# A change to a kernel

A Trainium2 kernel in raw Bass for eight cores. Each change is traced through the code before it is run; then its result is given, and at the end why.

## The inputs

The reference program's inputs, by name, type and shape, before any split over the cores:

~~~text
L0_attn_a_x: float32 [4, 2048, 256]
L0_attn_a_Wq: float32 [256, 256]
L0_attn_a_Wk: float32 [256, 256]
L0_attn_a_Wv: float32 [256, 256]
L0_attn_a_Wo: float32 [256, 256]
L0_attn_b_Wq: float32 [256, 256]
L0_attn_b_bq: float32 [256]
L0_attn_b_Wk: float32 [256, 256]
L0_attn_b_bk: float32 [256]
L0_attn_b_Wv: float32 [256, 256]
L0_attn_b_bv: float32 [256]
L0_ffn_W_r: float32 [256, 256]
L0_ffn_W_k: float32 [256, 256]
L0_ffn_W_v: float32 [256, 256]
L0_ffn_mu_r: float32 [256]
L0_ffn_mu_k: float32 [256]
~~~

## The kernel

This version passes the check below. Parts that the changes do not touch are left out, as marked.

~~~python
from collections import namedtuple
from contextlib import ExitStack
import concourse.bass as bass
from concourse import mybir
F32 = mybir.dt.float32
BF16 = mybir.dt.bfloat16
ALU = mybir.AluOpType
ACT = mybir.ActivationFunctionType
AX = mybir.AxisListType
P = 128
NCORES = 8
B, T, C = 4, 2048, 256
H, D = 16, 16
CH = C // P
BANK = 512
G = 4
HG = H // G
VW = 32
W = 64
# ... lines 20 to 22 left out
QW, SEG_TILES = 116, 5
QSEG = QW * SEG_TILES
L = 2 * QSEG
QT = 2 * SEG_TILES
QUARTER = T // 4
FAR_PART = T // 2 - QSEG
FAR_WIDTH, FAR_TILES = FAR_PART // 4, 4
FAR = 2 * FAR_PART
NK = FAR + L
# ... lines 32 to 50 stand in the diff
    return chunk.width * chunk.tiles
def wait_past(eng, semaphore, count):
    if count > 0:
        eng.wait_ge(semaphore, count)
def wait_last(eng, semaphores, n, each):
    for i, s in enumerate(semaphores):
        wait_past(eng, s, each * len(range(i, n, len(semaphores))))
def fill_values(eng, tiles):
# ... lines 59 to 74 stand in the diff
        return sum(it.on_vector for it in items[:n])
    seen, pairs = set(), []
    covered = set()
    for c, ch in enumerate(chunks):
# ... lines 79 to 84 left out
        return sum(len(p) for p in pairs_of[:c])
    def sb(name, shape, dt=F32):
        return memory.enter_context(nc.sbuf_tensor(f"{stage}_{name}", shape, dt))
    def sem(name):
        return ctx.enter_context(nc.semaphore(f"{stage}_{name}"))
    def psum(name, shape):
        return memory.enter_context(nc.psum_tensor(f"{stage}_{name}", shape, F32))
# ... lines 92 to 96 left out
        w_sb = [sb(f"w{n}_sb", [P, CH, C]) for n in "qkv"]
# ... lines 98 to 104 left out
    power = sb("power", [P, NJ])
    eps = sb("eps", [P, NJ])
# ... lines 107 to 115 stand in the diff
    if x_tiles is None:
        x_loaded = [sem(f"x_loaded{i}") for i in range(X_BUFFERS)]
    if not loaded:
        w_loaded = sem("w_loaded")
# ... lines 120 to 131 left out
    pool_rest_done = sem("pool_rest_done")
    dve_rest_done = sem("dve_rest_done")
    mid_done = sem("mid_done")
    pool_low_done = sem("pool_low_done")
    dve_low_done = sem("dve_low_done")
# ... lines 137 to 142 stand in the diff
            return xt[0:ch.width, c % X_BUFFERS, 0:ch.tiles]
        return x_tiles[0:ch.width, ch.start // QW:ch.start // QW + ch.tiles]
    def wait_stored(eng, chunks_stored, more=0):
        wait_last(eng, parts_stored, sum(it.chunk < chunks_stored for it in items) + more, 16)
    def sync(sp, loads_after):
        def load_x(c):
            ch = chunks[c]
            sp.dma_start(rows_of(c), x_rows[ch.start:ch.start + size(ch)].rearrange(
                "(j p) c -> p j c", p=ch.width)).then_inc(x_loaded[c % X_BUFFERS], 16)
# ... lines 152 to 159 stand in the diff
        for c, ch in enumerate(chunks):
            if x_tiles is None and c + X_BUFFERS < len(chunks):
                sp.wait_ge(xn_done, c + 1)
                load_x(c + X_BUFFERS)
            for i, it in enumerate(of_chunk[c], -len(of_chunk[c])):
                if it.on_vector:
                    sp.wait_ge(dve_low_done, on_dve(it.n) + 1)
                else:
# ... lines 168 to 174 stand in the diff
        ch = chunks[c]
        tiles = (slice(0, ch.width), c % 2, slice(0, ch.tiles))
# ... lines 177 to 182 left out
    def pool_first(gp, c):
# ... lines 184 to 211 stand in the diff
            dve.wait_ge(x_loaded[c % X_BUFFERS], 16 * (c // X_BUFFERS + 1))
# ... lines 213 to 223 left out
        ch = chunks[c]
# ... lines 225 to 231 left out
    def vector_first(dve, c):
# ... lines 233 to 236 left out
        statistics(dve, c)
# ... lines 238 to 243 stand in the diff
                    if items[it.n - 4].on_vector:
                        dve.wait_ge(dve_low_done, on_dve(it.n - 3))
# ... lines 246 to 252 left out
            own = [it for it in of_chunk[c] if it.on_vector]
# ... lines 254 to 260 stand in the diff
                    at = slice(part, part + rows)
                    op = dve.tensor_tensor(v_sb[at, slot, :, 0:D], pV[at, r % 2, a].rearrange("p (h d) -> p h d", d=D),
                                           v_bias[at].rearrange("p (h d) -> p h d", d=D), ALU.add)
                op.then_inc(v_done, 1)
            if c + 2 < len(chunks):
# ... lines 266 to 273 stand in the diff
            for h in range(CH):
# ... lines 275 to 277 left out
        def high(it):
# ... lines 279 to 285 stand in the diff
            if it.on_vector:
# ... lines 287 to 300 stand in the diff
                copy_T(c + 1)
            for it in its[1:]:
                mid(it)
    def tensor(pe):
# ... lines 305 to 314 left out
        if not loaded:
# ... lines 316 to 323 stand in the diff
                mm.then_inc(qk_ready, 1)
            if c + 1 < len(chunks):
                transpose(c + 1)
            for r in pairs_of[c]:
                wait_past(pe, v_done, r - 1)
                for a, (_, part, row, rows) in enumerate(pairs[r][1]):
                    for h in range(CH):
                        mm = pe.matmul(pV[part:part + rows, r % 2, a], xnT[:, h, row:row + rows], w_sb[2][:, h],
                                       start=(h == 0), stop=(h == CH - 1))
                mm.then_inc(v_ready, 1)
    def wait_psum_read(pe):
# ... lines 335 to 344 stand in the diff
KEY_TILES = [(i * FAR_WIDTH, FAR_WIDTH) for i in range(2 * FAR_TILES)] + [(FAR + i * QW, QW) for i in range(QT)]
FIRST_TILE = (2 * FAR_TILES, FAR_TILES, 0)
# ... lines 347 to 358 left out
UNITS = [u for n in range(len(TURNS)) for u in units_of(n)]
STARTS = [next(i for i, u in enumerate(UNITS) if u.turn == n) for n in range(len(TURNS))]
CHUNK_ENDS = [i for i, u in enumerate(UNITS) if u.last]
# ... lines 362 to 367 left out
        first = KEY_TILES[FIRST_TILE[s]][0]
        end = FAR_PART if s == EXTRA else FAR + (s * SEG_TILES + i + 1) * QW
        parts = -(-(end - first) // BANK)
# ... lines 371 to 377 left out
PIECES = [pieces_of(n) for n in range(len(TURNS))]
# ... lines 379 to 383 left out
    out, spent, done = [], 0, 0
    for u, cost in enumerate(unit_cost):
        rate = max([(needed[n] - spent) / sum(unit_cost[u:end + 1]) for n, end in due.items() if end >= u] + [0])
        target, first = spent + rate * cost, done
# ... lines 388 to 400 left out
    out, place = [], lead
    for at in range(steps):
# ... lines 403 to 409 left out
    flipped = bank[0:rows, 0:cols]
# ... lines 411 to 429 left out
def project_and_attend_full(nc, stage, consts, ident, identb, q_extra, k_extra, project_into, load_later, q_parts,
                            k_parts, v_sb, o_rows):
    with ExitStack() as ctx:
        def sb(name, shape, dt=F32):
            return ctx.enter_context(nc.sbuf_tensor(f"{stage}_{name}", shape, dt))
        def sem(name):
            return ctx.enter_context(nc.semaphore(f"{stage}_{name}"))
# ... lines 437 to 449 left out
        weights = sb("weights", [QW, len(LOCAL_TURNS), 2, ROWS])
# ... lines 451 to 454 left out
        flipped = sb("flipped", [ROWS, 2, QW])
# ... lines 456 to 462 left out
        q_local = sb("q_local", [FULL_ROWS, 2, H, QSEG], BF16)
        k_local = sb("k_local", [FULL_ROWS, H, NK - FAR_PART], BF16)
        pS = psum("pS", [P, 2, 2, BANK])
        pM = psum("pM", [P, RING_BANKS, BANK])
        pO = psum("pO", [P, BANK])
        ident_loaded = sem("ident_loaded")
# ... lines 469 to 475 stand in the diff
        maxes_set = sem("maxes_set")
        s_ready = sem("s_ready")
        p_ready = sem("p_ready")
        p_used = sem("p_used")
        ring_ready = sem("ring_ready")
        ring_read = sem("ring_read")
        negmax_done = sem("negmax_done")
        split_step = sem("split_step")
# ... lines 484 to 489 left out
        N_C, N_QK = 4, 7
# ... lines 491 to 507 stand in the diff
                            {STARTS[n] - MAX_STEPS + 1: [n] for n in range(1, len(TURNS))}, steps, lead)
# ... lines 509 to 515 left out
        def divided(i):
# ... lines 517 to 519 left out
            first = s * SEG_TILES + tile0
            out = o_rows[0:QW, first:first + tiles, g * HG * D:(g + 1) * HG * D].rearrange("p j (h d) -> p j h d", d=D)
# ... lines 522 to 532 stand in the diff
            eng.wait_ge(split_step, done + 2)
            eng.tensor_copy(max_parts[:, 1], max_rest[:, 0]).then_inc(split_step, 1)
            eng.wait_ge(split_step, done + 3)
            eng.tensor_tensor(max_rest[:, 1], max_rest[:, 0], max_parts[:, 1], ALU.subtract).then_inc(split_step, 1)
            eng.wait_ge(split_step, done + 4)
            eng.tensor_copy(max_parts[:, 2], max_rest[:, 1]).then_inc(split_step, 1)
# ... lines 539 to 579 stand in the diff
        @block.gpsimd
        def _(pool):
# ... lines 582 to 587 left out
            def merge(k, i, place):
# ... lines 589 to 601 left out
                pool.tensor_tensor(inv[:, 0:tiles], merged[:, 0:tiles, :, D:D + 1], power[:, 0:tiles], ALU.pow
# ... lines 603 to 624 stand in the diff
        def _(pe):
# ... lines 626 to 629 left out
            projection.wait_psum_read(pe)
# ... lines 631 to 644 stand in the diff
                                   start=False, stop=True)
                mm.then_inc(ring_ready, 1)
# ... lines 647 to 649 left out
            def turn_sums(bank, i):
                tiles = Q_CHUNKS[UNITS[CHUNK_ENDS[i]].chunk][1]
                pe.wait_ge(o_copied, i + 1)
# ... lines 653 to 659 stand in the diff
                if use.kind == "piece":
# ... lines 661 to 665 left out
                elif use.kind == "turn":
# ... lines 667 to 672 stand in the diff
                wait_past(pe, p_ready, 2 * (u - 1) + pair + 1)
                for a in range(2):
                    h = 2 * pair + a
                    mm = pe.matmul(pS[0:rows, pair, a, unit.lo:unit.width], keys(g * HG + h, key, rows),
                                   queries(s, g * HG + h, unit.start + unit.lo, unit.width - unit.lo),
                                   start=True, stop=not unit.diagonal)
                    if unit.diagonal:
                        mm = pe.matmul(pS[0:rows, pair, a, unit.lo:unit.lo + QW], identb[0:QW, 0:QW], mask_k[0:QW, 0:QW],
                                       start=False, stop=True)
                mm.then_inc(s_ready, 1)
# ... lines 683 to 698 left out
            for at, uses in enumerate(uses_at):
                pieces = [use for use in uses if use.kind == "piece"]
                if at < len(UNITS):
                    if at == 0:
                        for use in pieces[:EARLY]:
# ... lines 704 to 715 stand in the diff
                    values(at - 1)
# ... lines 717 to 743 left out
        def _(dve):
# ... lines 745 to 762 left out
            def weigh(bank, place, i):
# ... lines 764 to 774 left out
                if i == local_ends[-1]:
# ... lines 776 to 780 left out
                    dve.reciprocal(inv[:, 0:tiles], merged[:, 0:tiles, :, D:D + 1]).then_inc(last_step, 1)
                    dve.wait_ge(last_step, 2)
# ... lines 783 to 791 stand in the diff
                projection.vector_first(dve, c)
# ... lines 793 to 828 left out
        def sb(name, shape, dt=F32):
            return ctx.enter_context(nc.sbuf_tensor(f"{stage}_{name}", shape, dt))
        def sem(name):
            return ctx.enter_context(nc.semaphore(f"{stage}_{name}"))
# ... lines 833 to 852 left out
        pS = psum("pS", [P, 2, HG, 2 * P])
# ... lines 854 to 859 left out
        max_loaded = sem("max_loaded")
        s_ready = sem("s_ready")
        p_ready = sem("p_ready")
        o_ready = sem("o_ready")
        ring_ready = sem("ring_ready")
        ring_read = sem("ring_read")
        negmax_done = sem("negmax_done")
        split_step = sem("split_step")
        o_copied = sem("o_copied")
        inv_done = sem("inv_done")
        N_QK = 12
# ... lines 871 to 876 left out
        lead_pieces = sorted(BAND_PIECES, key=lambda p: p[1])
        first_late = next(i for i, (_, t) in enumerate(lead_pieces) if (t + 2) * P + W > LAST_CHUNK)
        lead = len(lead_pieces) + 1
# ... lines 880 to 921 left out
            def store_max(g):
                sp.wait_ge(split_step, 4 * g + 4)
                for s in range(3):
                    row = BAND_ROWS - 3 + s
                    sp.dma_start(q_op[row:row + 1, g * HG:(g + 1) * HG].rearrange("r h (t q) -> r (h t) q", q=P),
                                 max_parts[:, s]).then_inc(max_loaded, 16)
# ... lines 928 to 983 left out
            def scores(at, g, j):
                lo, hi = (P if j == 0 else 0), (P + LAST_Q if j == BT - 1 else 2 * P)
                edge = 0 if j == 0 else 2 if j == BT - 1 else 1
                wait_past(pe, p_ready, at - 1)
                for h in range(HG):
                    pe.matmul(pS[:, at % 2, h, lo:hi], identb[:], mask_k[:, edge, lo:hi], start=True, stop=False)
                    mm = pe.matmul(pS[:, at % 2, h, lo:hi], k_op[:, g * HG + h, j * P:(j + 1) * P],
                                   q_op[:, g * HG + h, (j - 1) * P + lo:(j - 1) * P + hi], start=False, stop=True)
                mm.then_inc(s_ready, 1)
# ... lines 993 to 1107 left out
def mix(nc, ctx, early, memory, stage, ident, x_tiles, o_rows, wo_sb, wr_sb, wk_sb, wv_sb, mu, out_rows, v_next):
    chunks = LOCAL_CHUNKS
    NC = len(chunks)
    def sb(name, shape, of=memory):
        return of.enter_context(nc.sbuf_tensor(f"{stage}_{name}", shape, F32))
    def sem(name):
        return ctx.enter_context(nc.semaphore(f"{stage}_{name}"))
# ... lines 1115 to 1129 left out
    xnT = sb("xnT", [P, CH, 1 + L])
# ... lines 1131 to 1165 left out
        first = chunks[c].start // QW
        return slice(first, first + chunks[c].tiles)
    pairs = [(c, n, ch.start // QW + 2 * n) for c, ch in enumerate(chunks) for n in range(ch.tiles // 2)]
    of_chunk = [[r for r, pair in enumerate(pairs) if pair[0] == c] for c in range(NC)]
    def pairs_before(c):
        return sum(len(rs) for rs in of_chunk[:c])
    def sync(sp):
        if out_rows is not None:
            for r, (c, n, tile) in enumerate(pairs):
                sp.wait_ge(x2_done, r + 1)
                sp.dma_start(out_rows[tile * QW:(tile + 2) * QW].rearrange("(j p) c -> p j c", p=QW),
                             x_tiles[0:QW, tile:tile + 2]).then_inc(x_stored, 16)
            sp.wait_ge(x_stored, 16 * len(pairs))
# ... lines 1179 to 1224 left out
        at = tiles_of(c)
# ... lines 1226 to 1236 left out
        at = tiles_of(c)
# ... lines 1238 to 1387 left out
    def wait_psum_read(pe):
        pe.wait_ge(xnT_done, 2 * NC)
        pe.wait_ge(gate_done, len(pairs))
        pe.wait_ge(prod_done, len(pairs))
    return Mix(sync, pool, residual, normal, vector, scalar, tensor, wait_rows, wait_psum_read)
# ... lines 1393 to 1399 stand in the diff
    with ExitStack() as ctx:
        def sb(name, shape, dt=F32, of=ctx):
# ... lines 1402 to 1410 stand in the diff
        wo_sb, wr_sb, wk_sb, wv_sb, *wb_sb = w_sb = [sb(f"{n}_sb", [P, CH, C]) for n in names]
# ... lines 1412 to 1414 left out
        mask_q = sb("mask_q", [P, 3, 2, 2 * P])
# ... lines 1416 to 1422 stand in the diff
            sp.dma_start(x_mid[:], x[FAR:NK].rearrange("(j p) c -> p j c", p=QW)).then_inc(loaded, 16)
# ... lines 1424 to 1437 left out
        def project_local(*memory):
# ... lines 1439 to 1444 stand in the diff
        v_band = sb("v_band", [P, BT, H, VW])
# ... lines 1446 to 1456 left out
    extra = 0 if inner else 1
    return np.concatenate([*far, *local, local[extra]]), extra
def constants(core):
# ... lines 1460 to 1462 left out
        parts = []
# ... lines 1464 to 1468 left out
    eye = np.eye(P, dtype=np.float32)
# ... lines 1470 to 1481 stand in the diff
    for i in range(3):
# ... lines 1483 to 1488 left out
        key = t * P - W + c
        return masked((c[None, :] >= p[:, None]) & (c[None, :] - p[:, None] <= P) & ((key >= 0) & (key < L))[None, :])
    def band_k(j):
        key = j * P - W + p
        valid = (c[None, :] >= p[:, None]) & (c[None, :] - p[:, None] <= P) & ((key >= 0) & (key < L))[:, None]
        return masked(valid)
    unmerged = np.zeros((QW, 2), np.float32)
# ... lines 1496 to 1501 stand in the diff
        "band_q": np.stack([np.stack([band_q(t), band_q(t + 1)], 1) for t in (0, 2, BT - 2)], 1).astype(np.float32),
# ... lines 1503 to 1513 left out
        return nc.dram_tensor(name, a.shape, _mybir.dt.from_np(a.dtype), kind="ExternalInput").ap()
# ... lines 1515 to 1525 left out
    consts = {n[6:]: given(n, a) for n, a in per_core[0].items() if n.startswith("const_")}
# ... lines 1527 to 1535 left out
~~~

## The check

Each version is built for the chip and then run in the instruction-level simulator with its race detector on. The run must end, and the outputs must be finite and agree with the reference within bounds. A version can fail by a data race, a semaphore race, a deadlock, NaN or inf, wrong values, a read of memory that it has not written, or a refusal by the build. The simulator fills memory that was never written with NaN and refuses most reads of bytes that still belong to an earlier tile.

## Change 1, to the kernel above

~~~diff
--- before.py
+++ after.py
@@ -32,19 +32,25 @@
 NT = NK + QSEG
 EXTRA = 2
 Chunk = namedtuple("Chunk", "start width tiles")
-Projection = namedtuple("Projection", "sync pool_first pool vector_first vector scalar tensor wait_stored wait_psum_read wait_done")
+Projection = namedtuple("Projection", "sync pool_first pool vector_first vector scalar tensor wait_stored wait_psum_read "
+                                      "wait_strips wait_computed wait_done")
 LOCAL_CHUNKS = [Chunk(0, QW, 2), Chunk(2 * QW, QW, 4), Chunk(6 * QW, QW, 4)]
-ALL_CHUNKS = [Chunk(NK, QW, 3), Chunk(NK + 3 * QW, QW, 2), Chunk(0, FAR_WIDTH, 4), Chunk(FAR_PART, FAR_WIDTH, 4),
+ALL_CHUNKS = [Chunk(NK, QW, 2), Chunk(NK + 2 * QW, QW, 3), Chunk(0, FAR_WIDTH, 4), Chunk(FAR_PART, FAR_WIDTH, 4),
               Chunk(FAR, QW, 3), Chunk(FAR + 3 * QW, QW, 2), Chunk(FAR + QSEG, QW, 3), Chunk(FAR + QSEG + 3 * QW, QW, 2)]
-EXTRA_CHUNKS = 3
+STRIP_CHUNKS = 3
+EARLY_SLOTS, APART_SLOTS = 9, 4
 Q_PART = [0, 0, 1, 1, 0, 2]
 K_PART = [0, 1, 0, 1, 2, 0]
 NPROD = len(Q_PART) * D
 Q_CHUNKS = [(0, 2), (2, 3)]
-STEPS = 3 * len(Q_CHUNKS)
+STEPS = 2 * len(Q_CHUNKS)
 NPOS = 3 * STEPS + 3
 FULL_ROWS = NPROD + NPOS + 3
 BAND_ROWS = NPROD + 3
+STRIP = P // HG
+STRIP_FIXED = D + len(Q_CHUNKS)
+STRIP_ROWS = STRIP_FIXED + 1
+Strips = namedtuple("Strips", "queries keys query_fixed key_fixed")
 def product_rows(s):
     return slice(s, NPROD, len(Q_PART))
 def size(chunk):
@@ -59,16 +65,23 @@
     eng.memset(tiles[:, :, :, D:D + 1], 1.0)
     return eng.memset(tiles[:, :, :, D + 1:VW], 0.0)
 def project(nc, ctx, memory, wait_rows, stage, ident, x_rows, x_tiles, weights, loaded, chunks, first_query, end_key, slots,
-            q_parts, k_parts, v_sb, v_tiles):
+            q_parts, k_parts, v_sb, v_tiles, kept_parts=None, strips=None):
     n_rows = max(ch.start + size(ch) for ch in chunks)
     Item = namedtuple("Item", "n chunk which half on_vector")
     items = []
+    Strip = namedtuple("Strip", "n chunk which group")
+    in_strips = []
     for c, ch in enumerate(chunks):
         which = [w for w, of in enumerate((ch.start >= first_query, ch.start < end_key)) if of]
+        if strips is not None and c < STRIP_CHUNKS:
+            in_strips += [Strip(len(in_strips) + g, c, which[0], g) for g in range(G)]
+            continue
         kinds = [(w, m) for m in range(CH) for w in which]
         for i, (which, m) in enumerate(kinds):
             items.append(Item(len(items), c, which, m, i == 3))
     of_chunk = [[it for it in items if it.chunk == c] for c in range(len(chunks))]
+    strips_of = [[st for st in in_strips if st.chunk == c] for c in range(len(chunks))]
+    query_strips = sum(st.which == 0 for st in in_strips)
     def on_pool(n):
         return sum(not it.on_vector for it in items[:n])
     def on_dve(n):
@@ -107,9 +120,17 @@
     rstd = sb("rstd", [P, 2, NJ])
     xn = sb("xn", [P, 2, NJ, C])
     xnT = sb("xnT", [P, CH, n_rows])
-    full = sb("full", [P, 4, BANK])
-    rest = sb("rest", [P, 4, BANK])
-    parts = sb("parts", [P, slots, 3, BANK], BF16)
+    columns = max(size(ch) for ch in chunks)
+    full = sb("full", [P, 4, columns])
+    rest = sb("rest", [P, 4, columns])
+    if kept_parts is None:
+        kept_parts = [sb("parts", [P, slots, 3, columns], BF16)]
+    parts = [tile[:, i] for tile in kept_parts for i in range(tile.shape[1])]
+    slots = len(parts)
+    if strips is not None:
+        w_strips = sb("w_strips", [P, 2, CH, G, HG, STRIP])
+        query_fixed = sb("query_fixed", [P, len(Q_CHUNKS), G])
+        key_fixed = sb("key_fixed", [P, FAR_PART])
     pT = psum("pT", [P, CH, BANK])
     pQK = psum("pQK", [P, 4, BANK])
     pV = psum("pV", [P, 2, 2, C])
@@ -137,6 +158,18 @@
     v_ready = sem("v_ready")
     v_done = sem("v_done")
     parts_stored = [sem(f"parts_stored{i}") for i in range(slots)]
+    if strips is not None:
+        fixed_loaded = sem("fixed_loaded")
+        w_strips_zero = sem("w_strips_zero")
+        w_strips_set = sem("w_strips_set")
+        strip_ready = sem("strip_ready")
+        query_strip_done = sem("query_strip_done")
+        key_strip_done = sem("key_strip_done")
+    def wait_strip(eng, n):
+        if n < query_strips:
+            eng.wait_ge(query_strip_done, n + 1)
+        else:
+            eng.wait_ge(key_strip_done, n - query_strips + 1)
     def rows_of(c):
         ch = chunks[c]
         if x_tiles is None:
@@ -152,8 +185,11 @@
         if x_tiles is None:
             load_x(0)
         if not loaded:
-            for w, src in zip((w_sb[1], w_sb[0], w_sb[2]), (weights[1], weights[0], weights[2])):
+            for w, src in zip(w_sb, weights):
                 sp.dma_start(w[:], src.rearrange("(h p) d -> p h d", p=P)).then_inc(w_loaded, 16)
+        if strips is not None:
+            sp.dma_start(query_fixed[:], strips.query_fixed).then_inc(fixed_loaded, 16)
+            sp.dma_start(key_fixed[:], strips.key_fixed).then_inc(fixed_loaded, 16)
         if x_tiles is None:
             for c in range(1, X_BUFFERS):
                 load_x(c)
@@ -168,7 +204,7 @@
                     sp.wait_ge(pool_low_done, on_pool(it.n) + 1)
                 dst, at = (q_parts, ch.start - first_query) if it.which == 0 else (k_parts, ch.start)
                 sp.dma_start(dst[:, it.half * P:(it.half + 1) * P, at:at + size(ch)].rearrange("s p t -> p s t"),
-                             parts[:, it.n % slots, :, 0:size(ch)]).then_inc(parts_stored[it.n % slots], 16)
+                             parts[it.n % slots][:, :, 0:size(ch)]).then_inc(parts_stored[it.n % slots], 16)
                 if (c, i) in loads_after:
                     loads_after[c, i]()
     def norm(gp, c):
@@ -184,28 +220,39 @@
         if c == 0:
             gp.memset(eps[:], EPS)
             gp.memset(power[:], -0.5).then_inc(const_set, 1)
+            if strips is not None:
+                gp.memset(w_strips[:], 0.0).then_inc(w_strips_zero, 1)
             gp.wait_ge(const_set, 1)
         norm(gp, c)
+        if c == 0 and strips is not None:
+            gp.wait_ge(w_loaded, 16 * len(w_sb))
+            gp.wait_ge(w_strips_zero, 1)
+            for w in range(2):
+                for h in range(CH):
+                    gp.tensor_copy(w_strips[:, w, h, :, :, 0:D], w_sb[w][:, h].rearrange("p (g j d) -> p g j d", g=G, d=D)
+                                   ).then_inc(w_strips_set, 1)
     def pool(gp):
         def take_high(it):
             cols = size(chunks[it.chunk])
             gp.wait_ge(high_done, it.n + 1)
             gp.tensor_tensor(rest[:, it.n % 4, 0:cols], full[:, it.n % 4, 0:cols],
-                             parts[:, it.n % slots, 0, 0:cols], ALU.subtract).then_inc(pool_rest_done, 1)
+                             parts[it.n % slots][:, 0, 0:cols], ALU.subtract).then_inc(pool_rest_done, 1)
         def take_mid(it):
             cols = size(chunks[it.chunk])
             gp.wait_ge(mid_done, it.n + 1)
-            gp.tensor_tensor(parts[:, it.n % slots, 2, 0:cols], rest[:, it.n % 4, 0:cols],
-                             parts[:, it.n % slots, 1, 0:cols], ALU.subtract).then_inc(pool_low_done, 1)
+            gp.tensor_tensor(parts[it.n % slots][:, 2, 0:cols], rest[:, it.n % 4, 0:cols],
+                             parts[it.n % slots][:, 1, 0:cols], ALU.subtract).then_inc(pool_low_done, 1)
         for c in range(len(chunks)):
             mine = [it for it in of_chunk[c] if not it.on_vector]
-            take_high(mine[0])
+            if mine:
+                take_high(mine[0])
             for i in range(1, len(mine)):
                 take_high(mine[i])
                 take_mid(mine[i - 1])
             if c + 2 < len(chunks):
                 norm(gp, c + 2)
-            take_mid(mine[-1])
+            if mine:
+                take_mid(mine[-1])
     def statistics(dve, c):
         ch = chunks[c]
         if x_tiles is None:
@@ -238,6 +285,12 @@
         normal(dve, c)
     def vector(dve):
         for c, ch in enumerate(chunks):
+            for st in strips_of[c]:
+                if st.which == 1:
+                    dve.wait_ge(fixed_loaded, 32)
+                    dve.wait_ge(strip_ready, st.n + 1)
+                    dve.tensor_tensor(strips.keys[:, st.group, ch.start:ch.start + size(ch)], pQK[:, st.n % 4, 0:size(ch)],
+                                      key_fixed[:, ch.start:ch.start + size(ch)], ALU.add).then_inc(key_strip_done, 1)
             for it in of_chunk[c]:
                 dve.wait_ge(qk_ready, it.n + 1)
                 if it.n >= 4:
@@ -254,7 +307,7 @@
             for it in own:
                 dve.wait_ge(high_done, it.n + 1)
                 dve.tensor_tensor(rest[:, it.n % 4, 0:size(ch)], full[:, it.n % 4, 0:size(ch)],
-                                  parts[:, it.n % slots, 0, 0:size(ch)], ALU.subtract).then_inc(dve_rest_done, 1)
+                                  parts[it.n % slots][:, 0, 0:size(ch)], ALU.subtract).then_inc(dve_rest_done, 1)
             for r in pairs_of[c]:
                 dve.wait_ge(v_ready, r + 1)
                 for a, (slot, part, _, rows) in enumerate(pairs[r][1]):
@@ -266,8 +319,8 @@
                 normal(dve, c + 2)
             for it in own:
                 dve.wait_ge(mid_done, it.n + 1)
-                dve.tensor_tensor(parts[:, it.n % slots, 2, 0:size(ch)], rest[:, it.n % 4, 0:size(ch)],
-                                  parts[:, it.n % slots, 1, 0:size(ch)], ALU.subtract).then_inc(dve_low_done, 1)
+                dve.tensor_tensor(parts[it.n % slots][:, 2, 0:size(ch)], rest[:, it.n % 4, 0:size(ch)],
+                                  parts[it.n % slots][:, 1, 0:size(ch)], ALU.subtract).then_inc(dve_low_done, 1)
     def scalar(act):
         def copy_T(c):
             ch = chunks[c]
@@ -279,7 +332,7 @@
             cols = size(chunks[it.chunk])
             act.wait_ge(full_done, it.n + 1)
             wait_past(act, parts_stored[it.n % slots], 16 * (it.n // slots))
-            act.activation(parts[:, it.n % slots, 0, 0:cols], full[:, it.n % 4, 0:cols], ACT.Copy
+            act.activation(parts[it.n % slots][:, 0, 0:cols], full[:, it.n % 4, 0:cols], ACT.Copy
                            ).then_inc(high_done, 1)
         def mid(it):
             cols = size(chunks[it.chunk])
@@ -287,14 +340,25 @@
                 act.wait_ge(dve_rest_done, on_dve(it.n) + 1)
             else:
                 act.wait_ge(pool_rest_done, on_pool(it.n) + 1)
-            act.activation(parts[:, it.n % slots, 1, 0:cols], rest[:, it.n % 4, 0:cols], ACT.Copy
+            act.activation(parts[it.n % slots][:, 1, 0:cols], rest[:, it.n % 4, 0:cols], ACT.Copy
                            ).then_inc(mid_done, 1)
+        def query_strip(st):
+            ch = chunks[st.chunk]
+            first = ch.start - chunks[0].start
+            act.wait_ge(fixed_loaded, 32)
+            act.wait_ge(strip_ready, st.n + 1)
+            act.activation(strips.queries[:, st.group, first:first + size(ch)], pQK[:, st.n % 4, 0:size(ch)], ACT.Identity,
+                           bias=query_fixed[:, st.chunk, st.group:st.group + 1], scale=0.25).then_inc(query_strip_done, 1)
         copy_T(0)
         for c in range(len(chunks)):
+            for st in strips_of[c]:
+                if st.which == 0:
+                    query_strip(st)
             its = of_chunk[c]
-            high(its[0])
-            high(its[1])
-            mid(its[0])
+            if its:
+                high(its[0])
+                high(its[1])
+                mid(its[0])
             for it in its[2:]:
                 high(it)
             if c + 1 < len(chunks):
@@ -316,8 +380,20 @@
             pe.wait_ge(w_loaded, 16 * len(w_sb))
         for c, ch in enumerate(chunks):
             pe.wait_ge(xnT_done, 2 * c + 2)
+            for st in strips_of[c]:
+                if st.n == 0:
+                    pe.wait_ge(w_strips_set, 2 * CH)
+                if st.n >= 4:
+                    wait_strip(pe, st.n - 4)
+                for h in range(CH):
+                    mm = pe.matmul(pQK[:, st.n % 4, 0:size(ch)],
+                                   w_strips[:, st.which, h, st.group].rearrange("p j d -> p (j d)"),
+                                   xnT[:, h, ch.start:ch.start + size(ch)], start=(h == 0), stop=(h == CH - 1))
+                mm.then_inc(strip_ready, 1)
             for it in of_chunk[c]:
                 wait_past(pe, full_done, it.n - 3)
+                if it.n < 4 and in_strips:
+                    wait_strip(pe, len(in_strips) - 4 + it.n)
                 for h in range(CH):
                     mm = pe.matmul(pQK[:, it.n % 4, 0:size(ch)], w_sb[it.which][:, h, it.half * P:(it.half + 1) * P],
                                    xnT[:, h, ch.start:ch.start + size(ch)], start=(h == 0), stop=(h == CH - 1))
@@ -335,10 +411,18 @@
         pe.wait_ge(xnT_done, 2 * len(chunks))
         pe.wait_ge(full_done, len(items))
         pe.wait_ge(v_done, len(pairs))
+    def wait_strips(eng):
+        wait_strip(eng, query_strips - 1)
+        wait_strip(eng, len(in_strips) - 1)
+    def wait_computed(eng):
+        eng.wait_ge(pool_low_done, on_pool(len(items)))
+        eng.wait_ge(dve_low_done, on_dve(len(items)))
+        eng.wait_ge(v_done, len(pairs))
     def wait_done(eng):
         wait_stored(eng, len(chunks))
         eng.wait_ge(v_done, len(pairs))
-    return Projection(sync, pool_first, pool, vector_first, vector, scalar, tensor, wait_stored, wait_psum_read, wait_done)
+    return Projection(sync, pool_first, pool, vector_first, vector, scalar, tensor, wait_stored, wait_psum_read, wait_strips,
+                      wait_computed, wait_done)
 Turn = namedtuple("Turn", "segment group")
 TURNS = [Turn(s, g) for s in (EXTRA, 1, 0) for g in range(G)]
 LOCAL_TURNS = [n for n, turn in enumerate(TURNS) if turn.segment != EXTRA]
@@ -469,7 +553,6 @@
         c_loaded = sem("c_loaded")
         later_loaded = sem("later_loaded")
         filled = sem("filled")
-        extra_loaded = [sem(f"extra_loaded{i}") for i in range(2)]
         k_loaded = [sem(f"k_loaded{i}") for i in range(2)]
         q_loaded = [[sem(f"q_loaded{s}{i}") for i in range(2)] for s in range(2)]
         max_loaded = sem("max_loaded")
@@ -491,17 +574,22 @@
         SPLIT_STEPS = 5
         FILL_SPLIT = 9
         HEADS = [(0, HG), (HG, H)]
-        def queries(s, h, first, width, rows=FULL_ROWS):
-            seg = q_extra[0:rows, 0] if s == EXTRA else q_local[0:rows, s]
-            return seg[:, h, first:first + width]
-        def keys(h, first, width, rows=FULL_ROWS):
-            return (k_extra[0:rows, h, first:first + width] if first < FAR_PART else
-                    k_local[0:rows, h, first - FAR_PART:first - FAR_PART + width])
+        def strip(h, maxima):
+            first = h % HG * STRIP
+            return slice(first, first + (STRIP_ROWS if maxima else STRIP_FIXED))
+        def queries(s, h, first, width, maxima=True):
+            if s == EXTRA:
+                return q_extra[strip(h, maxima), h // HG, first:first + width]
+            return q_local[0:FULL_ROWS if maxima else FULL_ROWS - 3, s, h, first:first + width]
+        def keys(h, first, width, maxima=True):
+            if first < FAR_PART:
+                return k_extra[strip(h, maxima), h // HG, first:first + width]
+            return k_local[0:FULL_ROWS if maxima else FULL_ROWS - 3, h, first - FAR_PART:first - FAR_PART + width]
         pS_banks = [pS[:, i // 2, i % 2] for i in range(4)]
         def lead_bank(i):
             i = i % LEAD_BANKS
             return pM[:, i] if i < RING_BANKS else pS_banks[i - RING_BANKS]
-        lead_pieces = sorted(PIECES[0], key=lambda p: p.head)
+        lead_pieces = PIECES[0]
         lead = len(lead_pieces) + 1
         steps = len(UNITS) + 2
         uses_at = ring_uses(dict(enumerate(spread_pieces())), {end + 2: [i] for i, end in enumerate(CHUNK_ENDS)},
@@ -522,11 +610,14 @@
             return out, merged[:, 0:tiles, :, 0:D], inv[:, 0:tiles].to_broadcast([QW, tiles, HG, D])
         finish_at = {STARTS[n] - MAX_STEPS: n for n in range(1, len(TURNS))}
         def splits_on_pool(n):
-            return 1 <= n < 2 * G
+            return n < 2 * G
+        def maxima_loaded(n):
+            return 16 * min(n, G) + 48 * max(n - G, 0)
         def split_maxima(eng, n, place):
             eng.wait_ge(ring_read, place + 1)
-            wait_past(eng, max_loaded, 48 * n)
-            done = SPLIT_STEPS * n
+            if n > G:
+                eng.wait_ge(max_loaded, maxima_loaded(n))
+            done = SPLIT_STEPS * (n - G)
             eng.tensor_copy(max_parts[:, 0], flipped[:, n % 2]).then_inc(split_step, 1)
             eng.wait_ge(split_step, done + 1)
             eng.tensor_tensor(max_rest[:, 0], flipped[:, n % 2], max_parts[:, 0], ALU.subtract).then_inc(split_step, 1)
@@ -539,41 +630,40 @@
         block = ctx.enter_context(nc.Block())
         @block.sync
         def _(sp):
-            def load_keys(dst, first, end, heads, signal):
+            def fix_keys(heads, signal):
                 lo, hi = heads
-                sp.dma_start(dst[NPROD:FULL_ROWS, lo:hi], consts["k_fixed"][:, first:end].rearrange(
-                    "r (a t) -> r a t", a=1).to_broadcast([NPOS + 3, hi - lo, end - first])).then_inc(signal, 16)
+                sp.dma_start(k_local[NPROD:FULL_ROWS, lo:hi], consts["k_fixed"][:, FAR_PART:NK].rearrange(
+                    "r (a t) -> r a t", a=1).to_broadcast([NPOS + 3, hi - lo, NK - FAR_PART])).then_inc(signal, 16)
+            def load_keys(heads, signal):
+                lo, hi = heads
                 for s in range(6):
-                    sp.dma_start(dst[product_rows(s), lo:hi], k_parts[K_PART[s], lo * D:hi * D, first:end].rearrange(
+                    sp.dma_start(k_local[product_rows(s), lo:hi], k_parts[K_PART[s], lo * D:hi * D, FAR_PART:NK].rearrange(
                         "(h d) t -> d h t", d=D)).then_inc(signal, 16)
-            def load_queries(dst, s, heads, signal):
+            def fix_queries(s, heads, signal):
                 lo, hi = heads
-                cols = slice(s * QSEG, (s + 1) * QSEG)
-                sp.dma_start(dst[NPROD:NPROD + NPOS, lo:hi], consts["q_fixed"][lo:hi, :, cols].rearrange(
-                    "h r t -> r h t")).then_inc(signal, 16)
+                sp.dma_start(q_local[NPROD:NPROD + NPOS, s, lo:hi], consts["q_fixed"][lo:hi, :, s * QSEG:(s + 1) * QSEG
+                    ].rearrange("h r t -> r h t")).then_inc(signal, 16)
+            def load_queries(s, heads, signal):
+                lo, hi = heads
                 for part in range(6):
-                    sp.dma_start(dst[product_rows(part), lo:hi], q_parts[Q_PART[part], lo * D:hi * D, cols].rearrange(
-                        "(h d) t -> d h t", d=D)).then_inc(signal, 16)
-            def load_extra_queries(i):
-                projection.wait_stored(sp, EXTRA_CHUNKS)
-                load_queries(q_extra[:, 0], EXTRA, HEADS[i], extra_loaded[i])
-            def load_extra_keys(i):
-                load_keys(k_extra, 0, FAR_PART, HEADS[i], extra_loaded[i])
+                    sp.dma_start(q_local[product_rows(part), s, lo:hi], q_parts[Q_PART[part], lo * D:hi * D,
+                        s * QSEG:(s + 1) * QSEG].rearrange("(h d) t -> d h t", d=D)).then_inc(signal, 16)
             def load_masks():
                 for dst, name in ((identb, "identb"), (mask_q, "mask_q"), (mask_k, "mask_k"), (unmerged, "unmerged")):
                     sp.dma_start(dst[:], consts[name]).then_inc(c_loaded, 16)
             sp.dma_start(ident[:], consts["ident"]).then_inc(ident_loaded, 16)
-            projection.sync(sp, {(0, -1): load_masks,
-                                 (EXTRA_CHUNKS, -1): lambda: load_extra_queries(0),
-                                 (EXTRA_CHUNKS + 1, -1): lambda: load_extra_keys(0),
-                                 (EXTRA_CHUNKS + 2, -1): lambda: load_extra_queries(1),
-                                 (EXTRA_CHUNKS + 3, -1): lambda: load_extra_keys(1)})
+            projection.sync(sp, {(STRIP_CHUNKS, -1): load_masks})
+            projection.wait_computed(sp)
+            for i in range(2):
+                fix_keys(HEADS[i], k_loaded[i])
+                fix_queries(1, HEADS[i], q_loaded[1][i])
             projection.wait_done(sp)
             for i in range(2):
-                load_keys(k_local, FAR_PART, NK, HEADS[i], k_loaded[i])
-                load_queries(q_local[:, 1], 1, HEADS[i], q_loaded[1][i])
+                load_keys(HEADS[i], k_loaded[i])
+                load_queries(1, HEADS[i], q_loaded[1][i])
             for i in range(2):
-                load_queries(q_local[:, 0], 0, HEADS[i], q_loaded[0][i])
+                fix_queries(0, HEADS[i], q_loaded[0][i])
+                load_queries(0, HEADS[i], q_loaded[0][i])
             sp.wait_ge(p_used, STARTS[G])
             loads = load_later(sp, later_loaded)
             sp.wait_ge(later_loaded, 16 * loads)
@@ -603,22 +693,25 @@
                                    ).then_inc(merge_done, 1)
                 pool.wait_ge(merge_done, 4 * k + 3)
                 pool.tensor_tensor(*divided(i), ALU.mult).then_inc(merge_done, 1)
-            def store_max(n):
+            def store_max(n, place):
                 s, g = TURNS[n]
-                pool.wait_ge(split_step, SPLIT_STEPS * (n + 1))
+                if s == EXTRA:
+                    pool.wait_ge(ring_read, place + 1)
+                    pool.dma_start(q_extra[STRIP_FIXED::STRIP, g].rearrange("r (t q) -> r t q", q=QW), flipped[:, n % 2]
+                                   ).then_inc(max_loaded, 16)
+                    return
+                pool.wait_ge(split_step, SPLIT_STEPS * (n - G + 1))
                 for part in range(3):
                     row = FULL_ROWS - 3 + part
-                    at = slice(row, row + 1)
-                    seg = q_extra[at, 0] if s == EXTRA else q_local[at, s]
-                    pool.dma_start(seg[:, g * HG:(g + 1) * HG].rearrange("r h (t q) -> r (h t) q", q=QW),
+                    pool.dma_start(q_local[row:row + 1, s, g * HG:(g + 1) * HG].rearrange("r h (t q) -> r (h t) q", q=QW),
                                    max_parts[:, part]).then_inc(max_loaded, 16)
-            store_max(0)
+            store_max(0, lead - 1)
             for uses in uses_at:
                 for use in uses:
                     if use.kind == "flip":
-                        if splits_on_pool(use.what):
+                        if use.what >= G and splits_on_pool(use.what):
                             split_maxima(pool, use.what, use.place)
-                        store_max(use.what)
+                        store_max(use.what, use.place)
                     elif use.kind == "turn" and use.what in local_ends:
                         merge(local_ends.index(use.what), use.what, use.place)
         @block.tensor
@@ -631,14 +724,14 @@
             def wait_loaded(s, first_group):
                 i = 0 if first_group else 1
                 if s == EXTRA:
-                    pe.wait_ge(extra_loaded[i], 2 * 16 * N_QK)
+                    projection.wait_strips(pe)
                 else:
                     pe.wait_ge(k_loaded[i], 16 * N_QK)
                     pe.wait_ge(q_loaded[s][i], 16 * N_QK)
             def piece_into(bank, p):
                 s, g = TURNS[p.turn]
-                h, rows = g * HG + p.head, FULL_ROWS - 3
-                mm = pe.matmul(bank[0:QW, 0:p.width], queries(s, h, p.tile * QW, QW, rows), keys(h, p.key, p.width, rows),
+                h = g * HG + p.head
+                mm = pe.matmul(bank[0:QW, 0:p.width], queries(s, h, p.tile * QW, QW, False), keys(h, p.key, p.width, False),
                                start=True, stop=not p.diagonal)
                 if p.diagonal:
                     mm = pe.matmul(bank[0:QW, p.width - QW:p.width], identb[0:QW, 0:QW], mask_q[0:QW, 0:QW],
@@ -653,7 +746,7 @@
                 for j in range(tiles):
                     mm = pe.transpose(bank[0:QW, j * P:(j + 1) * P], o_sb[:, j * QW:(j + 1) * QW], ident[:])
                 mm.then_inc(ring_ready, 1)
-            waited = {(EXTRA, True)}
+            waited = {(EXTRA, True), (EXTRA, False)}
             def use_ring(use):
                 wait_past(pe, ring_read, max(lead, use.place - RING_BANKS + 1))
                 bank = pM[:, use.place % RING_BANKS]
@@ -667,6 +760,15 @@
                     turn_sums(bank, use.what)
                 else:
                     flip_maxima(bank, use.what)
+            def scores_in_strips(u):
+                unit = UNITS[u]
+                g, (key, rows) = TURNS[unit.turn].group, KEY_TILES[unit.tile]
+                wait_past(pe, p_ready, 2 * u)
+                for h in range(HG):
+                    mm = pe.matmul(pS[0:rows, h // 2, h % 2, 0:unit.width], keys(g * HG + h, key, rows),
+                                   queries(EXTRA, g * HG + h, unit.start, unit.width), start=True, stop=True)
+                    if h % 2 == 1:
+                        mm.then_inc(s_ready, 1)
             def scores(u, pair):
                 unit = UNITS[u]
                 (s, g), (key, rows) = TURNS[unit.turn], KEY_TILES[unit.tile]
@@ -704,12 +806,17 @@
                             use_ring(use)
                         uses, pieces = uses[EARLY:], pieces[EARLY:]
                     if at in STARTS:
-                        pe.wait_ge(max_loaded, 48 * (UNITS[at].turn + 1))
+                        pe.wait_ge(max_loaded, maxima_loaded(UNITS[at].turn + 1))
                     cuts = [round(len(pieces) * f) for f in CUTS]
-                    scores(at, 0)
+                    in_strips = TURNS[UNITS[at].turn].segment == EXTRA
+                    if in_strips:
+                        scores_in_strips(at)
+                    else:
+                        scores(at, 0)
                     for use in pieces[:cuts[0]]:
                         use_ring(use)
-                    scores(at, 1)
+                    if not in_strips:
+                        scores(at, 1)
                     for use in pieces[cuts[0]:cuts[1]]:
                         use_ring(use)
                 if 1 <= at <= len(UNITS):
@@ -783,9 +890,12 @@
                     dve.tensor_tensor(*divided(i), ALU.mult)
             def take_maxima(bank, n, place):
                 dve.wait_ge(ring_ready, place + 1)
-                wait_past(dve, split_step, SPLIT_STEPS * (n - 1))
+                if n > G + 1:
+                    dve.wait_ge(split_step, SPLIT_STEPS * (n - 1 - G))
+                elif n > 1:
+                    dve.wait_ge(max_loaded, maxima_loaded(n - 1))
                 dve.tensor_copy(flipped[:, n % 2], bank[0:ROWS, 0:QW]).then_inc(ring_read, 1)
-                if not splits_on_pool(n):
+                if n >= G and not splits_on_pool(n):
                     split_maxima(dve, n, place)
             fill_values(dve, v_sb[:, 0:FILL_SPLIT]).then_inc(filled, 1)
             for c in range(2):
@@ -1393,7 +1503,7 @@
 def build(nc, ins, consts, out):
     def scratch(name, shape, dt=F32):
         return nc.dram_tensor(name, shape, dt, kind="Internal").ap()
-    q_parts = scratch("q_parts", [3, C, L + QSEG], BF16)
+    q_parts = scratch("q_parts", [3, C, L], BF16)
     k_parts = scratch("k_parts", [3, C, NK], BF16)
     x = ins["L0_attn_a_x"]
     v_full = [(k, 0, start, rows) for k, (start, rows) in enumerate(KEY_TILES)]
@@ -1402,9 +1512,11 @@
             return of.enter_context(nc.sbuf_tensor(name, shape, dt))
         ident = sb("ident", [P, P])
         identb = sb("identb", [P, P], BF16)
+        widest_chunk = max(size(ch) for ch in ALL_CHUNKS)
         with ExitStack() as extra:
-            q_extra = sb("q_extra", [FULL_ROWS, 1, H, QSEG], BF16, extra)
-            k_extra = sb("k_extra", [FULL_ROWS, H, FAR_PART], BF16, extra)
+            q_extra = sb("q_extra", [P, G, QSEG], F32, extra)
+            k_extra = sb("k_extra", [P, G, FAR_PART], F32, extra)
+            parts_at_first = sb("parts_at_first", [P, EARLY_SLOTS, 3, widest_chunk], BF16, extra)
         o_rows = sb("o_rows", [QW, QT, C])
         x_mid = sb("x_mid", [QW, QT, C])
         names = ("L0_attn_a_Wo", "L0_ffn_W_r", "L0_ffn_W_k", "L0_ffn_W_v", "L0_attn_b_Wq", "L0_attn_b_Wk", "L0_attn_b_Wv")
@@ -1416,7 +1528,8 @@
         mask_k = sb("mask_k", [P, 3, 2 * P], BF16)
         def project_all(*memory):
             return project(*memory, "proj_a", ident, x, None, [ins[f"L0_attn_a_W{n}"] for n in "qkv"], False,
-                           ALL_CHUNKS, FAR, NK, 8, q_parts, k_parts, v_far, v_full)
+                           ALL_CHUNKS, FAR, NK, None, q_parts, k_parts, v_far, v_full, [parts_at_first, parts_apart],
+                           Strips(q_extra, k_extra, consts["query_strips"], consts["key_strips"]))
         def load_later(sp, loaded):
             columns = [(mu[:, 0], "L0_ffn_mu_k"), (mu[:, 1], "L0_ffn_mu_r"), (qk_bias[:, 0], "L0_attn_b_bq"),
                        (qk_bias[:, 1], "L0_attn_b_bk")]
@@ -1439,6 +1552,7 @@
             return project(*memory, "proj_b", ident, None, x_mid, [*wb_sb, qk_bias, v_bias], True, LOCAL_CHUNKS, 0, L, 4,
                            q_parts, k_parts, v_band, V_BAND)
         with ExitStack() as values:
+            parts_apart = sb("parts_apart", [P, APART_SLOTS, 3, widest_chunk], BF16, values)
             v_far = sb("v_far", [P, len(KEY_TILES), H, VW], F32, values)
             project_and_attend_full(nc, "full", consts, ident, identb, q_extra, k_extra, project_all, load_later,
                                     q_parts, k_parts, v_far, o_rows)
@@ -1470,12 +1584,20 @@
     slope = three_parts(np.array([2.0 ** (-8.0 * h / H) for h in range(1, H + 1)], np.float32))
     position, extra = tokens_of(core)
     q_position, k_position = position[FAR:], position[:NK]
-    q_fixed = np.zeros((H, NPOS, L + QSEG), bf16)
+    q_fixed = np.zeros((H, NPOS, L), bf16)
     k_fixed = np.ones((NPOS + 3, NK), bf16)
+    query_strips = np.zeros((HG, STRIP, len(Q_CHUNKS), G), np.float32)
+    key_strips = np.zeros((HG, STRIP, FAR_PART), np.float32)
+    key_strips[:, STRIP_FIXED] = 1.0
     for s in range(3):
         for c, (tile0, tiles) in enumerate(Q_CHUNKS):
             step, q0 = s * len(Q_CHUNKS) + c, (s * SEG_TILES + tile0) * QW
             origin = round((q_position[q0] + tiles * QW / 2) / P) * P
+            if s == EXTRA:
+                for h in range(H):
+                    query_strips[h % HG, D + c, c, h // HG] = np.float32(2.0 ** (-8.0 * (h + 1) / H))
+                key_strips[:, D + c] = k_position[:FAR_PART] - origin
+                continue
             for i in range(3):
                 q_fixed[:, 3 * step + i, q0:q0 + tiles * QW] = slope[i][:, None]
                 k_fixed[3 * step + i] = (k_position // P * P - origin).astype(bf16)
@@ -1496,6 +1618,7 @@
     unmerged[:, 1 - extra] = -NEG
     return {
         "unmerged": unmerged,
+        "query_strips": query_strips.reshape(P, len(Q_CHUNKS), G), "key_strips": key_strips.reshape(P, FAR_PART),
         "ident": eye, "identb": eye.astype(bf16),
         "mask_q": masked(p[None, :] <= p[:, None]), "mask_k": masked(p[None, :] >= p[:, None]),
         "q_fixed": q_fixed, "k_fixed": k_fixed,
~~~

### Trace

1. The hunks, in order.
- Constants: chunks 0 and 1 are swapped to 2 and 3 tiles, STEPS becomes 4, and `Strips` and the slot counts are new.
- `project`: strip list; `parts` as a list over kept tiles; `w_strips`, `query_fixed`, `key_fixed`; six semaphores.
- SP: weight order and two fixed loads. Pool: zero and copy `w_strips`.
- DVE adds key strips, ACT adds query strips, PE adds strip matmuls into `pQK`.
- `wait_strips` and `wait_computed` are new.
- Attention: float32 `q_extra`/`k_extra`, no `extra_loaded`, fixed rows loaded early, EXTRA maxima stored unsplit, `scores_in_strips`.
- Build and host: smaller `q_parts`, new allocations, strip constants.

2. Sizes. QSEG = 580, FAR_PART = 1024 - 580 = 444, FAR = 888, NK = 2048. NPOS = 3*4+3 = 15 and FULL_ROWS = 96+15+3 = 114. A strip is 32 partitions: 16 products, 2 position rows and row 18 for the maximum. Chunks 0 and 1 start at NK or past it, so `which` is [0]; chunk 2 starts at 0, so it is [1]. That gives 12 strips and `query_strips` = 8. Query columns are 0:232 and 232:580, matching `Q_CHUNKS`; keys are 0:444. Every byte of both tensors is written.

3. Is `pQK` reused too early? Strip 4 waits for `query_strip_done` 1, strip 8 for 5, strip 11 for 8. Items 0 to 3 call `wait_strip(8..11)`, giving `key_strip_done` 1 to 4. Later items use `full_done`. Each bank is read before its rewrite.

4. Can the projection lock up? Pool waits for `w_loaded` 48 in `pool_first(0)`; SP issues the three loads after only the `ident` load and `load_x(0)`. PE needs `w_strips_set` 4, and there are 2*CH = 4 copies. The copies follow the memset through `w_strips_zero`. ACT does query strips 0..3, then `copy_T(1)`; PE issues strips 0..3, then `transpose(1)`. `fixed_loaded` is awaited only at its total, 32. Chunks without items skip `its[0]` and `mine[0]`. Callback (3, -1) exists because chunk 3 has two items, i = -2 and -1. No cycle appears.

5. Item counts: 2 for chunk 3 and 4 each for chunks 4 to 7, so 18; 14 are Pool's and 4 DVE's. There are 13 slots. Item 13 waits for `parts_stored[0]` at 16 before overwriting. `slots` is set before the semaphore list is made.

6. Do the early `fix_keys` and `fix_queries` overwrite projection data? `wait_computed` requires all lows and all V sums. The last V sum follows the PE reads of `xnT` and the weights; the lows follow ACT's mids and the reads of `full` and `rest`. The outstanding reads are the DMAs out of `parts`, now in `parts_at_first` and `parts_apart`, outside `memory`. Product loads into `k_local` follow `wait_done`. Each `k_loaded` gets 1+6 = 7 DMAs, equal to N_QK.

7. Does `parts_at_first` meet something live after `extra` closes? `q_extra` is 9280 bytes, `k_extra` 7104, and nine slots are 9*3*444*2 = 23976, in all 40360. The successors are `o_rows` 10240, `x_mid` 10240, seven weights 14336, `mask_q` 6144 and `mask_k` 1536: over 42000 even without the unprinted tensors. So if these lie in order, `parts_apart` and `v_far` begin past the overlay. Printed later loads wait for `p_used` at STARTS[G], after EXTRA, and SP has already passed `wait_done`. The full SBUF total cannot be formed.

8. EXTRA operands. The product columns of `w_strips` are zero at 16..31 of each strip; the ACT bias puts the slope in row D+c for chunk c and the DVE add puts position minus origin in key row D+c, with 1.0 in row 18. The scale 0.25 is applied to the product alone. Pieces use 18 rows, so row 18 is not read there. Local segments start at key 444 or 888, so `keys` never mixes a strip with `q_local`.

9. Row tiles. Four heads start at 0, 32, 64 and 96. Two row tiles must not write one bank together, as the Trainium skill's PSUM page warns. `pS[..., h // 2, h % 2]` gives four banks, and each ring piece has its own place, reused only after `ring_read`. The wait `p_ready >= 2u` covers both pairs of the previous unit. Increments at h = 1 and 3 keep two `s_ready` per unit; the Trainium skill's TensorE page says matmuls complete in program order, so h = 0 is covered. Width is at most 348, inside a bank.

10. Maximum stores. `q_extra[18::32, g]` names partitions 18, 50, 82 and 114, viewed [4, 5, 116]; the source is 20 rows of 116, head-major as in the local store. The local store likewise has differing shapes of equal element count ([1, 20, 116] against [20, 116]), though without a multi-partition first dimension; this remains a modest build risk. DMA into partition steps of dim 0 is within the SBUF rule.

11. Can `max_loaded` be satisfied by a mixture of two DMAs? DVE at n = 2 waits for 16, with DMA 1 perhaps in flight. DMA 1 needs flip 1, which PE issues at step STARTS[1]-MAX_STEPS+1. EXTRA turns have 4 key tiles times 2 chunks = 8 units, and PE waits for 16 at step 0, when only DMA 0 can increment. Flip 2 likewise follows PE's wait for 32 at STARTS[1], provided MAX_STEPS is shorter than a turn; its value is left out. The value 16 is therefore complete before DMA 1 starts.

12. `flipped` reuse: n = 3 waits for 32, n = 4 for 48, n = 5 for 64, each covering the DMA of n-2. n = 6 waits for `split_step` 5, which covers turn 4's split. In `split_maxima`, n = 5 waits for 64+48 = 112 before rewriting `max_parts`, and `done` is 5. PE at turn 4 also needs 112. Counts agree.

13. Host: `q_fixed` loses the third segment and steps run 0..3; EXTRA skips with `continue` after `origin`. `query_strips` reshapes to [128, 2, 4]. `q_parts` width 1160 covers the local chunks.

14. No fault follows from the printed lines. The riskiest new access is the early fixed-row DMA over projection memory, closed by `projection.wait_computed(sp)` with `parts` moved out. Residual risk lies in unseen space totals and the four-partition maximum store. The forecast is a pass.

Verdict before the run: it passes the check (chance of passing: 77 in 100).

### Result

The version passed the check. It also gave the right result on a Trainium2 chip.

## Why change 1 passed

A near version read memory that it had not written, or went out of bounds:

~~~text
RuntimeError: Attempt to read data for sbuf tensor v_far (id: 25) accessed memory that's potentially conflicting with
  - proj_a_parts (line 1509, 
~~~

From that version to this one (the hunks that bear on the fault; 6 others are left out):

~~~diff
--- before.py
+++ after.py
@@ -39,5 +39,5 @@
               Chunk(FAR, QW, 3), Chunk(FAR + 3 * QW, QW, 2), Chunk(FAR + QSEG, QW, 3), Chunk(FAR + QSEG + 3 * QW, QW, 2)]
 STRIP_CHUNKS = 3
-PART_SLOTS = 14
+EARLY_SLOTS, APART_SLOTS = 9, 4
 Q_PART = [0, 0, 1, 1, 0, 2]
 K_PART = [0, 1, 0, 1, 2, 0]
@@ -124,5 +124,8 @@
     full = sb("full", [P, 4, columns])
     rest = sb("rest", [P, 4, columns])
-    parts = sb("parts", [P, slots, 3, columns], BF16) if kept_parts is None else kept_parts
+    if kept_parts is None:
+        kept_parts = [sb("parts", [P, slots, 3, columns], BF16)]
+    parts = [tile[:, i] for tile in kept_parts for i in range(tile.shape[1])]
+    slots = len(parts)
     if strips is not None:
         w_strips = sb("w_strips", [P, 2, CH, G, HG, STRIP])
@@ -1510,8 +1513,9 @@
         ident = sb("ident", [P, P])
         identb = sb("identb", [P, P], BF16)
+        widest_chunk = max(size(ch) for ch in ALL_CHUNKS)
         with ExitStack() as extra:
             q_extra = sb("q_extra", [P, G, QSEG], F32, extra)
             k_extra = sb("k_extra", [P, G, FAR_PART], F32, extra)
-            parts = sb("proj_a_parts", [P, PART_SLOTS, 3, max(size(ch) for ch in ALL_CHUNKS)], BF16, extra)
+            parts_at_first = sb("parts_at_first", [P, EARLY_SLOTS, 3, widest_chunk], BF16, extra)
         o_rows = sb("o_rows", [QW, QT, C])
         x_mid = sb("x_mid", [QW, QT, C])
@@ -1525,5 +1529,5 @@
         def project_all(*memory):
             return project(*memory, "proj_a", ident, x, None, [ins[f"L0_attn_a_W{n}"] for n in "qkv"], False,
-                           ALL_CHUNKS, FAR, NK, PART_SLOTS, q_parts, k_parts, v_far, v_full, parts,
+                           ALL_CHUNKS, FAR, NK, None, q_parts, k_parts, v_far, v_full, [parts_at_first, parts_apart],
                            Strips(q_extra, k_extra, consts["query_strips"], consts["key_strips"]))
         def load_later(sp, loaded):
@@ -1549,4 +1553,5 @@
                            q_parts, k_parts, v_band, V_BAND)
         with ExitStack() as values:
+            parts_apart = sb("parts_apart", [P, APART_SLOTS, 3, widest_chunk], BF16, values)
             v_far = sb("v_far", [P, len(KEY_TILES), H, VW], F32, values)
             project_and_attend_full(nc, "full", consts, ident, identb, q_extra, k_extra, project_all, load_later,
~~~

The place most likely to break is the SBUF reuse after `extra` closes. `parts_at_first` is released there by name, yet the projection still writes it while `v_far` is being filled. The rule comes from the code and the message: a tensor used after its stack closes may share bytes only with tensors that are not live at the same time.

In the near version `proj_a_parts` had 14 slots, 14*3*444*2 = 37296 bytes per partition. With `q_extra` 9280 and `k_extra` 7104, the overlay reached 53680 bytes. Everything printed that is allocated between `extra` and `values` sums to 42496, plus tensors on left-out lines. `v_far` came next, and the message names that pair: a read of `v_far` conflicts with `proj_a_parts`. So its base lay below 53680.

Now nine slots take 23976 and the overlay ends at 40360, below 42496, assuming in-order placement. The other four, 10656 bytes, are `parts_apart`, allocated in `values` ahead of `v_far`, so they are live under their own name. `parts = [tile[:, i] for tile in kept_parts for i in range(tile.shape[1])]` joins them into 13 slots. The tensors that do lie over the released bytes are filled later, as far as the printed lines show: `x_mid` is loaded in `load_later`, whose call follows `wait_done` and `sp.wait_ge(p_used, STARTS[G])`, and `o_rows` is not loaded but written through `divided` for chunk ends in `local_ends`, which come after the EXTRA turns. The loads of the weights stand on left-out lines.

The trace in hindsight. Step 7 decided it, by adding 40360 against more than 42000 (42496 recounted). Step 14 ranked the early fixed-row DMA as riskiest, but only the overlay is shown to fail by a run; removing `wait_computed` is not run. The result settles step 10's doubt: the builder accepts the four-partition maximum store. It also settles that the unprinted space total fits. Steps 7 and 11 rested on left-out lines: the allocation order and extra tensors, and `MAX_STEPS` with `units_of`; both said so or stated the condition. Step 10's head order also leans on unprinted transposes.

To carry over. When a change enlarges or adds a tensor that is used after its allocation scope closes, add up the scope's bytes and check that they end before the first later tensor that is live at the same time.
